# Unit-count bookkeeping for the hi/lo split semaphores of the adjacency ring

A Trainium2 kernel in raw Bass, reviewed for correctness before it was run.

## The reference

~~~python
import numpy as np
import jax
import jax.numpy as jnp
def _softmax(x, axis=-1):
    return jax.nn.softmax(x, axis=axis)
def _gelu(x):
    return jax.nn.gelu(x, approximate=True)
def _silu(x):
    return jax.nn.silu(x)
def _sigmoid(x):
    return jax.nn.sigmoid(x)
def _layernorm(x, axis=-1, eps=1e-05):
    m = jnp.mean(x, axis=axis, keepdims=True)
    v = jnp.var(x, axis=axis, keepdims=True)
    return (x - m) / jnp.sqrt(v + eps)
def _scatter_add(tgt, idx, src, axis=0):
    return tgt.at[idx].add(src)
def _segment_sum(src, seg, n):
    return jax.ops.segment_sum(src, seg, n)
kernel_name = 'mk_adj_resnorm_d2_adj_r2_35a902'
def setup_inputs(seed: int=0):
    np.random.seed(seed)
    _w = jnp.asarray
    def _rec_inputs():
        import jax
        import jax.numpy as jnp
        _gk = jax.random.key(seed)
        x = 7.22e-05 + 1 * jax.random.normal(jax.random.fold_in(_gk, 1), (4096, 256), jnp.float32)
        _w = (1.0 + jnp.arange(4096, dtype=jnp.float32)) ** (-0.5)
        _w = _w / _w.mean()
        _pij = jnp.clip(0.00390625 * _w[:, None] * _w[None, :], 0.0, 1.0)
        _a = jax.random.uniform(jax.random.fold_in(_gk, 2), (4096, 4096)) < _pij
        _a = jnp.logical_or(_a, jnp.eye(4096, dtype=bool))
        _af = _a.astype(jnp.float32)
        _af = _af * jax.random.uniform(jax.random.fold_in(_gk, 3), (4096, 4096), jnp.float32, 0.05, 1)
        adj = _af
        return (x, adj)
    x, adj = _rec_inputs()
    def _L0_gnn_setup():
        import jax, jax.numpy as jnp
        import numpy as np
        N = 8192
        F_IN = 256
        F_OUT = 256
        key = jax.random.key(seed)
        k = jax.random.split(key, 6)
        h = jax.random.normal(k[0], (N, F_IN), dtype=jnp.float32)
        adj = jax.random.uniform(k[1], (N, N), dtype=jnp.float32)
        W_neigh = jax.random.normal(k[2], (F_OUT, F_IN), dtype=jnp.float32) * (1.0 / np.sqrt(F_IN))
        b_neigh = jax.random.normal(k[3], (F_OUT,), dtype=jnp.float32) * 0.01
        W_self = jax.random.normal(k[4], (F_OUT, F_IN), dtype=jnp.float32) * (1.0 / np.sqrt(F_IN))
        b_self = jax.random.normal(k[5], (F_OUT,), dtype=jnp.float32) * 0.01
        return {'h': h, 'adj': adj, 'W_neigh': W_neigh, 'b_neigh': b_neigh, 'W_self': W_self, 'b_self': b_self}
    _L0_gnn_all = _L0_gnn_setup()
    _L0_gnn_in = {k: v for k, v in _L0_gnn_all.items() if k in ('W_neigh', 'b_neigh', 'W_self', 'b_self')}
    del _L0_gnn_all
    def _L1_gnn_setup():
        import jax, jax.numpy as jnp
        import numpy as np
        N = 4096
        DIN = 256
        DOUT = 256
        key = jax.random.key(seed)
        k1, k2, k3 = jax.random.split(key, 3)
        x = jax.random.normal(k1, (N, DIN), dtype=jnp.float32)
        adj = jax.random.uniform(k2, (N, N), dtype=jnp.float32)
        W = jax.random.normal(k3, (DIN, DOUT), dtype=jnp.float32) * (1.0 / np.sqrt(DIN))
        b = jnp.zeros((DOUT,), dtype=jnp.float32)
        return {'x': x, 'adj': adj, 'W': W, 'b': b}
    _L1_gnn_all = _L1_gnn_setup()
    _L1_gnn_in = {k: v for k, v in _L1_gnn_all.items() if k in ('W', 'b')}
    del _L1_gnn_all
    return {'x': x, 'adj': adj, 'L0_gnn_W_neigh': _L0_gnn_in['W_neigh'], 'L0_gnn_b_neigh': _L0_gnn_in['b_neigh'], 'L0_gnn_W_self': _L0_gnn_in['W_self'], 'L0_gnn_b_self': _L0_gnn_in['b_self'], 'L1_gnn_W': _L1_gnn_in['W'], 'L1_gnn_b': _L1_gnn_in['b']}
def reference(x, adj, L0_gnn_W_neigh, L0_gnn_b_neigh, L0_gnn_W_self, L0_gnn_b_self, L1_gnn_W, L1_gnn_b):
    import jax
    import jax.numpy as jnp
    def _L0_gnn_ref(h, adj, W_neigh, b_neigh, W_self, b_self):
        import jax, jax.numpy as jnp
        import numpy as np
        N = 8192
        F_IN = 256
        F_OUT = 256
        deg = jnp.sum(adj, axis=1, keepdims=True) + 1e-05
        adj_norm = adj / deg
        h_neigh = adj_norm @ h
        out = h_neigh @ W_neigh.T + b_neigh + h @ W_self.T + b_self
        return jax.nn.relu(out)
    def _L1_gnn_ref(x, adj, W, b):
        import jax, jax.numpy as jnp
        import numpy as np
        N = 4096
        DIN = 256
        DOUT = 256
        rowsum = adj.sum(axis=1)
        d_inv_sqrt = jnp.where(rowsum > 0, rowsum ** (-0.5), 0.0)
        normalized_adj = d_inv_sqrt[:, None] * adj * d_inv_sqrt[None, :]
        support = normalized_adj @ x
        out = support @ W + b
        return jax.nn.relu(out)
    x = _layernorm(x + _L0_gnn_ref(x, adj, L0_gnn_W_neigh, L0_gnn_b_neigh, L0_gnn_W_self, L0_gnn_b_self), axis=-1)
    x = _layernorm(x + _L1_gnn_ref(x, adj, L1_gnn_W, L1_gnn_b), axis=-1)
    return x
_drawn_inputs = setup_inputs
def setup_inputs(seed=0):
    import zlib
    import numpy as np
    out = dict(_drawn_inputs(seed))
    spreads = {'L1_gnn_b': (0.0, 0.1)}
    factors = {'L0_gnn_b_neigh': 8.0, 'L0_gnn_b_self': 8.0}
    for name, (base, spread) in spreads.items():
        noise = np.random.default_rng([zlib.crc32(name.encode()), seed]).standard_normal(out[name].shape)
        drawn = base * np.exp(spread * noise) if base else spread * noise
        out[name] = jnp.asarray(drawn.astype(out[name].dtype))
    for name, factor in factors.items():
        out[name] = (out[name] * factor).astype(out[name].dtype)
    return out
~~~

## The kernel before

This version passed the check below.

~~~python
import numpy as np
import concourse.bass as bass
from concourse import mybir
from contextlib import ExitStack
N = 4096
F = 256
P = 128
FH = F // P
JT = N // P
IB = 512
NB = N // IB
TB = IB // P
UJ = 2
NU = JT // UJ
UW = UJ * IB
RING = 4
XC = 4
WHOLE = XC // UJ
NXC = JT // XC
ZOWN = JT - TB
EPS_DEG = 1e-5
EPS_NORM = 1e-5
TINY = 1e-35
def build(nc, x_nat, xt_in, adj_in, wn_in, bn_in, ws_in, bs_in, w1_in, b1_in, out):
    f32 = mybir.dt.float32
    f32r = mybir.dt.float32r
    ALU = mybir.AluOpType
    ACT = mybir.ActivationFunctionType
    ctx = ExitStack()
    with ctx:
        def sb(name, shape, dt=f32):
            return ctx.enter_context(nc.sbuf_tensor(name, shape, dt))
        def sem(name):
            return ctx.enter_context(nc.semaphore(name))
        x1_dram = nc.dram_tensor("x1_scratch", [NB, TB, P, F], f32, kind="Internal").ap()
        xs = sb("xs", [P, JT, 2, F], f32r)
        zs = sb("zs", [P, ZOWN, 2, F], f32r)
        raw = sb("raw", [P, RING, UW])
        hi = sb("hi", [P, RING, UW], f32r)
        lo = sb("lo", [P, RING, UW], f32r)
        acc = sb("acc", [P, 2, UW])
        st_hi = sb("st_hi", [P, FH, IB], f32r)
        st_lo = sb("st_lo", [P, FH, IB], f32r)
        xt = sb("xt_sb", [P, FH, IB])
        wn = sb("wn_sb", [P, 2, FH, F], f32r)
        ws = sb("ws_sb", [P, 2, FH, F], f32r)
        w1_hi, w1_lo = xs[:, TB], xs[:, TB + 1]
        res = sb("res", [P, TB, F])
        tt = sb("tt", [P, TB, F])
        bias0 = sb("bias0", [P, F])
        bias1 = sb("bias1", [P, F])
        bias_s = sb("bias_s", [P, F])
        ones = sb("ones", [P, 1])
        free_mark = sb("free_mark", [P, 1])
        root_in = sb("root_in", [P, 2 * TB])
        root = sb("root", [P, 2 * TB])
        inv_root = sb("inv_root", [P, 2 * TB])
        newton = sb("newton", [P, 2 * TB])
        rs = root_in[:, TB:2 * TB]
        rstd = inv_root[:, 0:TB]
        pos = sb("pos", [P, TB])
        rdeg = sb("rdeg", [P, TB])
        d_all = sb("d_all", [P, JT])
        d_cur = sb("d_cur", [P, TB])
        stats = sb("stats", [P, TB, 6])
        mv = sb("mv", [P, TB, 2])
        sums = sb("sums", [P, TB])
        nmean = sb("nmean", [P, TB])
        squares = sb("squares", [P, TB])
        nmr = sb("nmr", [P, TB])
        ps_main = [ctx.enter_context(nc.psum_tensor(f"ps_main{i}", [P, FH, IB], f32)) for i in range(2)]
        ps_epi = ctx.enter_context(nc.psum_tensor("ps_epi", [P, TB, 2 * F], f32))
        raw_full = [sem(f"raw_full{s}") for s in range(RING)]
        x_first_full = sem("x_first_full")
        x_full = [sem(f"x_full{s}") for s in range(2)]
        wn_full, ws_full, w1_full, bias_full = sem("wn_full"), sem("ws_full"), sem("w1_full"), sem("bias_full")
        xt_full, res_full = sem("xt_full"), sem("res_full")
        tt_stored = sem("tt_stored")
        ones_set = sem("ones_set")
        xh_ready, xl_ready = sem("xh_ready"), sem("xl_ready")
        wh_ready, wl_ready = sem("wh_ready"), sem("wl_ready")
        xth_ready, xtl_ready = sem("xth_ready"), sem("xtl_ready")
        h_ready, l_ready, acc_done = sem("h_ready"), sem("l_ready"), sem("acc_done")
        acc_folded = sem("acc_folded")
        unit_done = sem("unit_done")
        sth_ready, stl_ready = sem("sth_ready"), sem("stl_ready")
        rs_summed, rs_copied = sem("rs_summed"), sem("rs_copied")
        tile_done, tile_read = sem("tile_done"), sem("tile_read")
        root_ready, root_taken = sem("root_ready"), sem("root_taken")
        mean_ready, squares_ready = sem("mean_ready"), sem("squares_ready")
        norm_ready = sem("norm_ready")
        d_ready = sem("d_ready")
        x1_ready, zh_ready, z_ready = sem("x1_ready"), sem("zh_ready"), sem("z_ready")
        half_done, y_ready = sem("half_done"), sem("y_ready")
        dve_chain = sem("dve_chain")
        block = ctx.enter_context(nc.Block())
        def slot(u):
            return u % RING
        def is_last(e):
            return isinstance(e, int) and e == NB - 1
        def is_first(b):
            return isinstance(b, int) and b == 0
        def splits(g):
            return g - WHOLE
        def z_tile(t, e):
            if is_last(e):
                return xs[:, t:t + 1]
            return zs[:, bass.ds(e * TB + t, 1)]
        def moving_weight(layer, part, k):
            if layer == 0:
                return wn[:, part, k, :]
            return (w1_lo if part else w1_hi)[:, k, :]
        def stationary(layer, part, jt, f):
            if layer == 0:
                return xs[:, jt, part, f * P:(f + 1) * P]
            src = zs[:, jt] if jt < ZOWN else xs[:, jt - ZOWN]
            return src[:, part, f * P:(f + 1) * P]
        def layers(eng, one_block, last_epilogue):
            for layer in range(2):
                one_block(layer, 0, 0, None if layer == 0 else (0, NB - 1))
                with eng.Fori(1, NB - 1, 2) as b:
                    one_block(layer, b, 1, (layer, b - 1))
                    one_block(layer, b + 1, 0, (layer, b))
                one_block(layer, NB - 1, 1, (layer, NB - 2))
            last_epilogue((1, NB - 1))
        @block.sync
        def _(sp):
            def load_x(c):
                if c >= 2:
                    sp.wait_ge(xl_ready, c - 1)
                if c == 2:
                    sp.wait_ge(unit_done, WHOLE)
                dst = (res, tt)[c % 2]
                sp.dma_start(dst[:, :, :], x_nat[c]).then_inc(x_full[c % 2], 16)
            def load_x_first():
                sp.dma_start(res[:, 0:UJ, :], x_nat[0, :, 0:UJ, :]).then_inc(x_first_full, 16)
            def load_weights():
                sp.dma_start(xt[:, :, 0:F], wn_in).then_inc(wn_full, 16)
                sp.dma_start(xt[:, :, F:2 * F], ws_in).then_inc(ws_full, 16)
                for dst, src in ((bias0, bn_in), (bias_s, bs_in), (bias1, b1_in)):
                    sp.dma_start(dst[:, :], src.rearrange("(a n) -> a n", a=1).to_broadcast([P, F]))\
                      .then_inc(bias_full, 16)
            def load_xt(b, u):
                if u != (6 if is_first(b) else 3):
                    return
                if is_first(b):
                    sp.wait_ge(wl_ready, 2)
                sp.dma_start(xt[:, :, :], xt_in[b]).then_inc(xt_full, 16)
            def load_residual(layer, e):
                if layer == 1:
                    sp.wait_ge(tt_stored, (NB + 1) * 16)
                rows = x_nat[e] if layer == 0 else x1_dram[e].rearrange("t p f -> p t f")
                sp.dma_start(res[:, :, :], rows).then_inc(res_full, 16)
            def one_block(layer, b, parity, epi):
                g0 = b * NU + layer * NB * NU
                for u in range(NU):
                    if epi is None and u == 0:
                        load_x_first()
                    if not (epi is None and u < RING):
                        if epi is None and u - RING < WHOLE:
                            sp.wait_ge(unit_done, u - RING + 1)
                        else:
                            sp.wait_ge(l_ready, splits(g0 + (u - RING + 1)))
                        if layer == 0 or (is_first(b) and u < RING):
                            sp.wait_ge(acc_done, g0 + (u - RING + 1))
                    sp.dma_start(raw[:, slot(u), :], adj_in[b, u]).then_inc(raw_full[slot(u)], 16)
                    if layer == 0:
                        load_xt(b, u)
                    if epi is None:
                        if u == 0:
                            sp.dma_start(res[:, UJ:XC, :], x_nat[0, :, UJ:XC, :]).then_inc(x_full[0], 16)
                        elif u % 2 == 1 and u < NU - 1:
                            load_x((u + 1) // 2)
                        if u == 2:
                            load_weights()
                    elif u == 2:
                        load_residual(*epi)
                        if layer == 1 and is_first(b):
                            sp.dma_start(xt[:, :, 0:F], w1_in).then_inc(w1_full, 16)
            def last_epilogue(epi):
                load_residual(*epi)
                for t in range(TB // 2):
                    sp.wait_ge(y_ready, t + 1)
                    sp.dma_start(out[NB - 1, t], tt[:, t, :]).then_inc(tt_stored, 16)
                sp.wait_ge(tt_stored, (2 * NB + TB) * 16)
            layers(sp, one_block, last_epilogue)
        @block.gpsimd
        def _(pool):
            pool.memset(ones[:, :], 1.0).then_inc(ones_set, 1)
            pool.memset(free_mark[:, :], 0.0).then_inc(tt_stored, 16)
        @block.scalar
        def _(act):
            def split_hi(dst, src):
                return act.activation(dst, src, ACT.Copy)
            def prologue(b, v):
                if v == 9:
                    act.wait_ge(xt_full, (b + 1) * 16)
                    if not is_first(b):
                        act.wait_ge(tile_done, b * TB)
                    split_hi(st_hi[:, :, :], xt[:, :, :]).then_inc(xth_ready, 1)
            def before_unit(n, parity, v):
                if v == 3:
                    act.wait_ge(unit_done, (n + 1) * NU)
                    split_hi(st_hi[:, :, :], ps_main[parity][:, :, :]).then_inc(sth_ready, 1)
            def square_tiles(n, pair):
                act.wait_ge(mean_ready, n * 2 + (pair + 1))
                for t in (2 * pair, 2 * pair + 1):
                    act.activation(ps_epi[:, t, 0:F], tt[:, t, :], ACT.Square, bias=nmean[:, t:t + 1],
                                   accum_out=squares[:, t:t + 1]).then_inc(squares_ready, 1)
            def norm_tile(n, t):
                if t == 0:
                    act.wait_ge(norm_ready, n + 1)
                act.activation(tt[:, t, :], tt[:, t, :], ACT.Identity, bias=nmr[:, t:t + 1],
                               scale=rstd[:, t:t + 1]).then_inc(x1_ready, 1)
            def z_hi(n, e, t):
                act.wait_ge(x1_ready, n * TB + (t + 1))
                act.activation(z_tile(t, e)[:, 0, 0, :], tt[:, t, :], ACT.Copy,
                               scale=d_cur[:, t:t + 1]).then_inc(zh_ready, 1)
            def after_unit(layer, e, v):
                n = e + layer * NB
                if v in (8, 10):
                    square_tiles(n, v // 2 - 4)
                if v == 11:
                    act.wait_ge(root_ready, n + 1)
                    m = 2 * TB if layer == 0 else TB
                    act.activation(root[:, 0:m], root_in[:, 0:m], ACT.Sqrt).then_inc(root_taken, 1)
                if v == 13:
                    norm_tile(n, 0)
                    norm_tile(n, 1)
                    if layer == 0:
                        z_hi(n, e, 0)
                if v == 14:
                    norm_tile(n, 2)
                    norm_tile(n, 3)
                    if layer == 0:
                        z_hi(n, e, 1)
                if v == 15:
                    if layer == 0:
                        z_hi(n, e, 2)
                        z_hi(n, e, 3)
                    act.wait_ge(x1_ready, (n + 1) * TB)
                    dst = (x1_dram if layer == 0 else out)[e]
                    act.dma_start(dst.rearrange("t p f -> p t f"), tt[:, :, :]).then_inc(tt_stored, 16)
            def one_block(layer, b, parity, epi):
                g0 = b * NU + layer * NB * NU
                k0 = b * (NU // RING) + layer * NB * (NU // RING)
                for u in range(NU):
                    if epi is None:
                        if u % 2 == 0:
                            c = u // 2
                            if c == 0:
                                act.wait_ge(x_first_full, 16)
                            act.wait_ge(x_full[c % 2], 16 * (c // 2 + 1))
                            split_hi(xs[:, c * XC:(c + 1) * XC, 0, :], (res, tt)[c % 2][:, :, :])\
                                .then_inc(xh_ready, 1)
                        if u == 5:
                            act.wait_ge(wn_full, 16)
                            split_hi(wn[:, 0], xt[:, :, 0:F]).then_inc(wh_ready, 1)
                            act.wait_ge(ws_full, 16)
                            split_hi(ws[:, 0], xt[:, :, F:2 * F]).then_inc(wh_ready, 1)
                    else:
                        before_unit(epi[1] + epi[0] * NB, 1 - parity, u)
                        if layer == 1 and is_first(b) and u == 6:
                            act.wait_ge(w1_full, 16)
                            split_hi(w1_hi, xt[:, :, 0:F]).then_inc(wh_ready, 1)
                    if layer == 0:
                        prologue(b, u)
                    if epi is None and u < WHOLE:
                        continue
                    act.wait_ge(raw_full[slot(u)], (k0 + (u // RING + 1)) * 16)
                    if not (epi is None and u < RING):
                        act.wait_ge(unit_done, g0 + (u - RING + 1))
                    split_hi(hi[:, slot(u), :], raw[:, slot(u), :]).then_inc(h_ready, 1)
                    if epi is not None:
                        after_unit(*epi, u)
            def last_epilogue(epi):
                for f in range(FH):
                    act.wait_ge(half_done, f + 1)
                    split_hi(st_hi[:, f, :], ps_main[1][:, f, :]).then_inc(sth_ready, 1)
                act.wait_ge(root_ready, 2 * NB)
                act.activation(root[:, 0:TB], root_in[:, 0:TB], ACT.Sqrt).then_inc(root_taken, 1)
                act.wait_ge(norm_ready, 2 * NB)
                for t in range(TB // 2, TB):
                    act.activation(tt[:, t, :], tt[:, t, :], ACT.Identity, bias=nmr[:, t:t + 1],
                                   scale=rstd[:, t:t + 1]).then_inc(x1_ready, 1)
                for i, t in enumerate(range(TB // 2, TB)):
                    act.wait_ge(x1_ready, (2 * NB - 1) * TB + i + 1)
                    act.dma_start(out[NB - 1, t], tt[:, t, :]).then_inc(tt_stored, 16)
            layers(act, one_block, last_epilogue)
        LINKS = (4 + 2 * TB + 4, 1 + TB + 4)
        @block.vector
        def _(dve):
            links = [0, 0]
            def link(ins):
                links[0] += 1
                return ins.then_inc(dve_chain, 1)
            def linked(but=0):
                dve.wait_ge(dve_chain, links[1] + links[0] - but)
            def split_lo(dst, src, hi_part):
                return dve.tensor_tensor(dst, src, hi_part.bitcast(f32), ALU.subtract)
            def prologue(b, v, p):
                if (v, p) == (9, 1):
                    dve.wait_ge(xth_ready, b + 1)
                    split_lo(st_lo[:, :, :], xt[:, :, :], st_hi[:, :, :]).then_inc(xtl_ready, 1)
            def begin(layer, e):
                links[0], links[1] = 0, e * LINKS[layer] + (NB * LINKS[0] if layer else 0)
            def degrees(e, p):
                if p == 0:
                    dve.wait_ge(rs_summed, e + 1)
                    link(dve.tensor_copy(rs, ps_epi[:, TB - 1, 0:TB]))
                if p == 1:
                    linked()
                    link(dve.tensor_scalar(rdeg[:, :], rs, EPS_DEG, None, ALU.add))
                    dve.tensor_scalar(pos[:, :], rs, 0.0, None, ALU.is_gt).then_inc(rs_copied, 1)
                if p == 2:
                    linked()
                    link(dve.reciprocal(rdeg[:, :], rdeg[:, :]))
                    link(dve.tensor_scalar(rs, rs, TINY, None, ALU.max))
            def scale_product(layer, n, t):
                dve.wait_ge(tile_done, n * TB + (t + 1))
                if t == 0:
                    dve.wait_ge(tt_stored, (n + 1) * 16)
                    linked()
                ins = dve.scalar_tensor_tensor(
                    out=tt[:, t, :], in0=ps_epi[:, t, 0:F], scalar=(rdeg, d_cur)[layer][:, t:t + 1],
                    in1=(bias0, bias1)[layer][:, :], op0=ALU.mult, op1=ALU.add)
                if layer == 0:
                    link(ins)
                else:
                    ins.then_inc(tile_read, 1)
            def add_self(n, t):
                linked()
                dve.tensor_tensor(tt[:, t, :], ps_epi[:, t, F:2 * F], tt[:, t, :], ALU.add)\
                   .then_inc(tile_read, 1)
            def add_residual(n, t):
                if t == 0:
                    dve.wait_ge(res_full, (n + 1) * 16)
                dve.wait_ge(tile_read, n * TB + (t + 1))
                link(dve.scalar_tensor_tensor(out=tt[:, t, :], in0=tt[:, t, :], scalar=0.0, in1=res[:, t, :],
                                              op0=ALU.max, op1=ALU.add, accum_out=sums[:, t:t + 1]))
            def negate_means(pair):
                linked()
                at = slice(2 * pair, 2 * pair + 2)
                dve.tensor_scalar(nmean[:, at], sums[:, at], -1.0 / F, None, ALU.mult).then_inc(mean_ready, 1)
            def root_argument(n):
                dve.wait_ge(squares_ready, (n + 1) * TB)
                dve.tensor_scalar(root_in[:, 0:TB], squares[:, :], 1.0 / F, EPS_NORM, ALU.mult, ALU.add)\
                   .then_inc(root_ready, 1)
            def newton_step(layer, n, step):
                m = 2 * TB if layer == 0 else TB
                r, q, a = inv_root[:, 0:m], newton[:, 0:m], root_in[:, 0:m]
                if step == 0:
                    dve.wait_ge(root_taken, n + 1)
                    link(dve.reciprocal(r, root[:, 0:m]))
                if step == 1:
                    linked()
                    link(dve.scalar_tensor_tensor(out=q, in0=a, scalar=-0.5, in1=r, op0=ALU.mult, op1=ALU.mult))
                if step == 2:
                    linked()
                    link(dve.tensor_tensor(q, q, r, ALU.mult))
                if step == 3:
                    linked()
                    link(dve.scalar_tensor_tensor(out=r, in0=q, scalar=1.5, in1=r, op0=ALU.add, op1=ALU.mult))
            def norm_scales(layer, e):
                linked()
                if layer == 0:
                    r_sum = inv_root[:, TB:2 * TB]
                    dve.tensor_tensor(d_cur[:, :], r_sum, pos[:, :], ALU.mult).then_inc(d_ready, 1)
                    dve.tensor_tensor(d_all[:, bass.ds(e * TB, TB)], r_sum, pos[:, :], ALU.mult)
                dve.tensor_tensor(nmr[:, :], nmean[:, :], rstd, ALU.mult).then_inc(norm_ready, 1)
            def z_lo(n, e, t):
                dve.wait_ge(zh_ready, n * TB + (t + 1))
                z = z_tile(t, e)
                dve.scalar_tensor_tensor(out=z[:, 0, 1, :], in0=tt[:, t, :], scalar=d_cur[:, t:t + 1],
                                         in1=z[:, 0, 0, :].bitcast(f32), op0=ALU.mult,
                                         op1=ALU.subtract).then_inc(z_ready, 1)
            def epilogue(layer, e, parity, v, p):
                n = e + layer * NB
                if (v, p) == (0, 0):
                    begin(layer, e)
                if (v, p) == (0, 1) and layer == 0:
                    dve.wait_ge(acc_done, (e + 1) * NU)
                    a = acc[:, parity, :]
                    dve.tensor_tensor(a[:, 0:IB], a[:, 0:IB], a[:, IB:UW], ALU.add).then_inc(acc_folded, 1)
                if (v, p) == (3, 0):
                    dve.wait_ge(sth_ready, n + 1)
                    split_lo(st_lo[:, :, :], ps_main[parity][:, :, :], st_hi[:, :, :]).then_inc(stl_ready, 1)
                if v == 4 and layer == 0:
                    degrees(e, p)
                if (v, p) == (4, 0) and layer == 1:
                    link(dve.tensor_copy(d_cur[:, :], d_all[:, bass.ds(e * TB, TB)]))
                if 5 <= v < 5 + TB:
                    if p == 0:
                        scale_product(layer, n, v - 5)
                    if p == 1 and layer == 0:
                        add_self(n, v - 5)
                    if p == 2:
                        add_residual(n, v - 5)
                if v in (7, 9) and p == 1:
                    negate_means((v - 7) // 2)
                if (v, p) == (11, 0):
                    root_argument(n)
                if (v, p) == (11, 2):
                    newton_step(layer, n, 0)
                if v == 12:
                    newton_step(layer, n, p + 1)
                if (v, p) == (13, 0):
                    norm_scales(layer, e)
                if v == 15 and layer == 0:
                    z_lo(n, e, p)
                    if p == 2:
                        z_lo(n, e, 3)
            def one_block(layer, b, parity, epi):
                g0 = b * NU + layer * NB * NU
                def place(u, p):
                    if epi is not None:
                        epilogue(*epi, 1 - parity, u, p)
                    if layer == 0:
                        prologue(b, u, p)
                for u in range(NU):
                    if epi is None:
                        if u % 2 == 0:
                            c = u // 2
                            at = slice(c * XC, (c + 1) * XC)
                            dve.wait_ge(xh_ready, c + 1)
                            split_lo(xs[:, at, 1, :], (res, tt)[c % 2][:, :, :], xs[:, at, 0, :])\
                                .then_inc(xl_ready, 1)
                        if u == 5:
                            for i, (w, cols) in enumerate(((wn, slice(0, F)), (ws, slice(F, 2 * F)))):
                                dve.wait_ge(wh_ready, i + 1)
                                split_lo(w[:, 1], xt[:, :, cols], w[:, 0]).then_inc(wl_ready, 1)
                        if u == 7:
                            dve.wait_ge(bias_full, 48)
                            dve.tensor_tensor(bias0[:, :], bias0[:, :], bias_s[:, :], ALU.add)
                    elif layer == 1 and is_first(b) and u == 6:
                        dve.wait_ge(wh_ready, 3)
                        split_lo(w1_lo, xt[:, :, 0:F], w1_hi).then_inc(wl_ready, 1)
                    place(u, 0)
                    if epi is None and u < WHOLE:
                        dve.wait_ge(raw_full[slot(u)], 16)
                    else:
                        dve.wait_ge(h_ready, splits(g0 + (u + 1)))
                        split_lo(lo[:, slot(u), :], raw[:, slot(u), :], hi[:, slot(u), :]).then_inc(l_ready, 1)
                    place(u, 1)
                    if layer == 0:
                        a = acc[:, parity, :]
                        if u == 0:
                            dve.tensor_copy(a, raw[:, slot(u), :]).then_inc(acc_done, 1)
                        else:
                            dve.wait_ge(acc_done, g0 + u)
                            dve.tensor_tensor(a, a, raw[:, slot(u), :], ALU.add).then_inc(acc_done, 1)
                    place(u, 2)
                assert epi is None or links[0] == LINKS[epi[0]], links
            def last_epilogue(epi):
                layer, e = epi
                n = e + layer * NB
                begin(layer, e)
                link(dve.tensor_copy(d_cur[:, :], d_all[:, e * TB:(e + 1) * TB]))
                for f in range(FH):
                    dve.wait_ge(sth_ready, n + 1 + f)
                    split_lo(st_lo[:, f, :], ps_main[1][:, f, :], st_hi[:, f, :]).then_inc(stl_ready, 1)
                for t in range(TB + 2):
                    if t < TB:
                        scale_product(layer, n, t)
                    if 1 <= t <= TB:
                        add_residual(n, t - 1)
                    if t >= 2:
                        linked(but=1)
                        link(dve.bn_stats(stats[:, t - 2, :], tt[:, t - 2, :]))
                linked()
                for t in range(TB):
                    last = dve.bn_aggr(mv[:, t, :], stats[:, t, :])
                link(last)
                linked()
                dve.tensor_scalar(root_in[:, 0:TB], mv[:, :, 1], EPS_NORM, None, ALU.add).then_inc(root_ready, 1)
                for step in range(4):
                    newton_step(layer, n, step)
                linked()
                dve.scalar_tensor_tensor(out=nmr[:, :], in0=mv[:, :, 0], scalar=-1.0, in1=rstd,
                                         op0=ALU.mult, op1=ALU.mult).then_inc(norm_ready, 1)
                dve.wait_ge(norm_ready, 2 * NB)
                for t in range(TB // 2):
                    dve.tensor_scalar(tt[:, t, :], tt[:, t, :], rstd[:, t:t + 1], nmr[:, t:t + 1],
                                      ALU.mult, ALU.add).then_inc(y_ready, 1)
            layers(dve, one_block, last_epilogue)
        @block.tensor
        def _(pe):
            def product(ps, rows, weight):
                passes = [(st_hi, 0), (st_hi, 1), (st_lo, 0)]
                for k in range(FH):
                    for q, (st, part) in enumerate(passes):
                        last = pe.matmul(ps, st[:, k, rows], weight(part, k),
                                         start=(k == 0 and q == 0), stop=(k == FH - 1 and q == 2))
                return last
            def prologue(b, u):
                if 9 <= u < 9 + TB:
                    t = u - 9
                    if t == 0:
                        pe.wait_ge(wl_ready, 2)
                        pe.wait_ge(xtl_ready, b + 1)
                    product(ps_epi[:, t, F:2 * F], slice(t * P, (t + 1) * P), lambda part, k: ws[:, part, k, :])
            def epilogue(layer, e, parity, u):
                n = e + layer * NB
                if u == 0 and layer == 0:
                    pe.wait_ge(acc_folded, e + 1)
                    pe.wait_ge(ones_set, 1)
                    for t in range(TB):
                        last = pe.matmul(ps_epi[:, TB - 1, t:t + 1], acc[:, parity, t * P:(t + 1) * P],
                                         ones[:, :], start=True, stop=True)
                    last.then_inc(rs_summed, 1)
                if 1 <= u < 1 + TB:
                    t = u - 1
                    if t == 0:
                        pe.wait_ge(stl_ready, n + 1)
                    if t == TB - 1 and layer == 0:
                        pe.wait_ge(rs_copied, e + 1)
                    product(ps_epi[:, t, 0:F], slice(t * P, (t + 1) * P),
                            lambda part, k: moving_weight(layer, part, k)).then_inc(tile_done, 1)
            def one_block(layer, b, parity, epi):
                g0 = b * NU + layer * NB * NU
                ps = ps_main[parity]
                for u in range(NU):
                    if epi is None and u < WHOLE:
                        pe.wait_ge(x_full[0] if u else x_first_full, 16)
                        pe.wait_ge(raw_full[slot(u)], 16)
                        for f, q in [(f, q) for f in range(FH) for q in range(UJ)]:
                            jt = u * UJ + q
                            last = pe.matmul(ps[:, f, :], res[:, jt, f * P:(f + 1) * P],
                                             raw[:, slot(u), q * IB:(q + 1) * IB], start=(jt == 0), stop=False)
                        last.then_inc(unit_done, 1)
                        continue
                    if epi is None and u % 2 == 0:
                        pe.wait_ge(xl_ready, u // 2 + 1)
                    if layer == 1 and epi[0] == 0:
                        pe.wait_ge(z_ready, UJ * (u + 1))
                    if layer == 1 and epi[0] == 1 and isinstance(epi[1], int) is False and u == 0:
                        pe.wait_ge(wl_ready, 3)
                    pe.wait_ge(l_ready, splits(g0 + (u + 1)))
                    ends = layer == 1 and is_last(b) and u == NU - 1
                    for f, q in [(f, q) for f in range(FH) for q in range(UJ)]:
                        jt = u * UJ + q
                        cols = slice(q * IB, (q + 1) * IB)
                        for i, (part, mov) in enumerate(((0, hi), (0, lo), (1, hi))):
                            last = pe.matmul(ps[:, f, :], stationary(layer, part, jt, f), mov[:, slot(u), cols],
                                             start=(jt == 0 and i == 0), stop=(jt == JT - 1 and i == 2))
                        if ends and q == UJ - 1:
                            last.then_inc(half_done, 1)
                    if not ends:
                        last.then_inc(unit_done, 1)
                    if epi is not None:
                        epilogue(*epi, 1 - parity, u)
                    if layer == 0:
                        prologue(b, u)
            def last_epilogue(epi):
                n = 2 * NB - 1
                passes = [(st_hi, 0), (st_hi, 1), (st_lo, 0)]
                for k in range(FH):
                    pe.wait_ge(stl_ready, n + 1 + k)
                    for t in range(TB):
                        for q, (st, part) in enumerate(passes):
                            last = pe.matmul(ps_epi[:, t, 0:F], st[:, k, t * P:(t + 1) * P],
                                             moving_weight(1, part, k),
                                             start=(k == 0 and q == 0), stop=(k == FH - 1 and q == 2))
                        if k == FH - 1:
                            last.then_inc(tile_done, 1)
            layers(pe, one_block, last_epilogue)
def kernel(x, adj, L0_gnn_W_neigh, L0_gnn_b_neigh, L0_gnn_W_self, L0_gnn_b_self, L1_gnn_W, L1_gnn_b):
    import concourse.bacc as bacc
    from concourse.bass_utils import run_bass_kernel_spmd
    as_np = np.asarray
    x, adj = as_np(x), as_np(adj)
    def contraction_rows(w):
        return np.ascontiguousarray(w.reshape(FH, P, F).transpose(1, 0, 2))
    arrays = {
        "x_nat": np.ascontiguousarray(x.reshape(NB, TB, P, F).transpose(0, 2, 1, 3)),
        "xt": np.ascontiguousarray(x.T.reshape(FH, P, NB, IB).transpose(2, 1, 0, 3)),
        "adj_t": np.ascontiguousarray(adj.T.reshape(NU, UJ, P, NB, IB).transpose(3, 0, 2, 1, 4))
                   .reshape(NB, NU, P, UW),
        "wn": contraction_rows(as_np(L0_gnn_W_neigh).T),
        "bn": as_np(L0_gnn_b_neigh),
        "ws": contraction_rows(as_np(L0_gnn_W_self).T),
        "bs": as_np(L0_gnn_b_self),
        "w1": contraction_rows(as_np(L1_gnn_W)),
        "b1": as_np(L1_gnn_b),
    }
    nc = bacc.Bacc("TRN2", target_bir_lowering=False, num_devices=1)
    args = [nc.dram_tensor(name, a.shape, mybir.dt.from_np(a.dtype), kind="ExternalInput").ap()
            for name, a in arrays.items()]
    out = nc.dram_tensor("out", (NB, TB, P, F), mybir.dt.float32, kind="ExternalOutput").ap()
    build(nc, *args, out)
    r = run_bass_kernel_spmd(nc, [arrays], core_ids=[0])
    return r.results[0]["out"].reshape(N, F)
~~~

## The change

The first two adjacency units are multiplied whole and never split, so `h_ready` and `l_ready` lag the global unit index by `WHOLE`, and every wait had to correct for it through `splits()`. The change seeds both semaphores with `WHOLE` from GpSimd at kernel start, using tiny memsets as carriers in the way `tt_stored` was already seeded. All waits can then be written directly as the unit index plus one, and the helper goes away.

~~~diff
--- before.py
+++ after.py
@@ -50,9 +50,9 @@
         bias0 = sb("bias0", [P, F])
         bias1 = sb("bias1", [P, F])
         bias_s = sb("bias_s", [P, F])
         ones = sb("ones", [P, 1])
-        free_mark = sb("free_mark", [P, 1])
+        marks = sb("marks", [P, 3])
         root_in = sb("root_in", [P, 2 * TB])
         root = sb("root", [P, 2 * TB])
         inv_root = sb("inv_root", [P, 2 * TB])
         newton = sb("newton", [P, 2 * TB])
@@ -99,10 +99,8 @@
         def is_last(e):
             return isinstance(e, int) and e == NB - 1
         def is_first(b):
             return isinstance(b, int) and b == 0
-        def splits(g):
-            return g - WHOLE
         def z_tile(t, e):
             if is_last(e):
                 return xs[:, t:t + 1]
             return zs[:, bass.ds(e * TB + t, 1)]
@@ -159,9 +157,9 @@
                     if not (epi is None and u < RING):
                         if epi is None and u - RING < WHOLE:
                             sp.wait_ge(unit_done, u - RING + 1)
                         else:
-                            sp.wait_ge(l_ready, splits(g0 + (u - RING + 1)))
+                            sp.wait_ge(l_ready, g0 + (u - RING + 1))
                         if layer == 0 or (is_first(b) and u < RING):
                             sp.wait_ge(acc_done, g0 + (u - RING + 1))
                     sp.dma_start(raw[:, slot(u), :], adj_in[b, u]).then_inc(raw_full[slot(u)], 16)
                     if layer == 0:
@@ -186,9 +184,11 @@
             layers(sp, one_block, last_epilogue)
         @block.gpsimd
         def _(pool):
             pool.memset(ones[:, :], 1.0).then_inc(ones_set, 1)
-            pool.memset(free_mark[:, :], 0.0).then_inc(tt_stored, 16)
+            pool.memset(marks[:, 0:1], 0.0).then_inc(tt_stored, 16)
+            pool.memset(marks[:, 1:2], 0.0).then_inc(h_ready, WHOLE)
+            pool.memset(marks[:, 2:3], 0.0).then_inc(l_ready, WHOLE)
         @block.scalar
         def _(act):
             def split_hi(dst, src):
                 return act.activation(dst, src, ACT.Copy)
@@ -438,9 +438,9 @@
                     place(u, 0)
                     if epi is None and u < WHOLE:
                         dve.wait_ge(raw_full[slot(u)], 16)
                     else:
-                        dve.wait_ge(h_ready, splits(g0 + (u + 1)))
+                        dve.wait_ge(h_ready, g0 + (u + 1))
                         split_lo(lo[:, slot(u), :], raw[:, slot(u), :], hi[:, slot(u), :]).then_inc(l_ready, 1)
                     place(u, 1)
                     if layer == 0:
                         a = acc[:, parity, :]
@@ -534,9 +534,9 @@
                     if layer == 1 and epi[0] == 0:
                         pe.wait_ge(z_ready, UJ * (u + 1))
                     if layer == 1 and epi[0] == 1 and isinstance(epi[1], int) is False and u == 0:
                         pe.wait_ge(wl_ready, 3)
-                    pe.wait_ge(l_ready, splits(g0 + (u + 1)))
+                    pe.wait_ge(l_ready, g0 + (u + 1))
                     ends = layer == 1 and is_last(b) and u == NU - 1
                     for f, q in [(f, q) for f in range(FH) for q in range(UJ)]:
                         jt = u * UJ + q
                         cols = slice(q * IB, (q + 1) * IB)
~~~

## The check

The check is the build for the chip, then a run in the instruction-level simulator with its race detector on. The run must end, and the outputs must be finite and agree with the reference within bounds. The ways it can end:

A. it passes
B. a data race: two accesses to the same memory (SBUF, PSUM or DRAM) that nothing orders, a PSUM bank conflict among them
C. a semaphore race: a wait that different increments can meet, or an increment or clear that is not ordered with a wait and can change what the wait sees
D. deadlock or hang: instructions wait on each other for ever, whether the build finds the cycle, the simulator stops, or the run times out
E. NaN or inf turns up in an output or on the way
F. wrong values: finite, but they differ from the reference by more than the check allows
G. a read of memory that was never written or still holds another tile's data, or an access out of bounds
H. the build refuses the kernel: no space, an operand or instruction that the hardware rules do not allow, or a check of the builder such as low-precision accumulation
I. the chip stops the program with an error

## The review, before the run

**Totals.** `WHOLE = XC // UJ = 2`. ScalarE and VectorE each skip u = 0 and 1 of the first block, so each posts 2·8·16 − 2 = 254 increments. With the seed both semaphores end at 256, and the last wait is 240 + 15 + 1 = 256. The unseeded `unit_done` and its waits are unchanged. Values above 255 are not new: `tt_stored` already reaches 320 and each `raw_full` 1024.

**Individual waits.**
- VectorE at u = 2 waits `h_ready >= 3`, which is seed 2 plus the first split.
- In block 0, SP at u = 6 waits `l_ready >= 3`, which is unit 2's low part.
- In block 1 at u = 0, SP waits 16 − 3 = 13, which is seed 2 plus the eleven splits of units 2..12.

All three equal the old waits shifted by two. All four former uses of `splits` were changed, and no caller remains.

**Data safety.** The seed is one increment of 2. `h_ready >= g+1` therefore means at least g−1 ScalarE increments whether or not the seed has landed, which covers unit g. The same holds for `l_ready`. A late seed can only delay a consumer, so `hi`, `lo` and `raw` gain no data race, and the values are unchanged.

**Marks buffer.** `marks` is [P, 3], and three memsets write disjoint columns that nobody reads. It costs 8 bytes more per partition than `free_mark`. A compute increment other than 1 was already accepted, with 16 on `tt_stored`.

**Deadlock.** The GpSimd memsets wait on nothing, so the seeds always arrive. No cycle is added.

**Least trustworthy: two unordered producers on one semaphore.** `h_ready` is now raised by GpSimd, `pool.memset(marks[:, 1:2], 0.0).then_inc(h_ready, WHOLE)`, and by ScalarE, `split_hi(hi[:, slot(u), :], ...).then_inc(h_ready, 1)`. ScalarE never waits for the seed.

Can VectorE's first wait, `h_ready >= 3`, be met without the seed? That needs three ScalarE increments, from u = 2, 3 and 4:
- u = 2 and 3 need only loaded `raw`, the second x chunk and the preceding splits.
- u = 4 needs `x_full[0] >= 32`. SP issues that load after `xl_ready >= 1` and `unit_done >= 2`.
- u = 4 also needs the second fill of slot 0, which SP issues after `unit_done >= 1` and `acc_done >= 1`.
- VectorE posts `xl_ready` 1 and `acc_done` 1 at u = 0, before it reaches the wait at u = 2. PE posts `unit_done` 1 and 2 from the whole-precision units, which need neither `hi` nor `lo`.

So nothing holds ScalarE's third increment behind that wait. The wait can be met by {seed, first split} or by {first three splits}. In real time the seed lands long before the first DMA completes, but no semaphore says so.

`l_ready` is built the same way: `pool.memset(marks[:, 2:3], 0.0).then_inc(l_ready, WHOLE)` is unordered with VectorE's increments. PE's first wait of 3 can in principle be met by different sets too.

**Why the older seed is different.** For `tt_stored`, VectorE's `dve.wait_ge(tt_stored, (n + 1) * 16)` at n = 0 precedes everything that leads to the first store. Only the memset can meet 16, and every later increment is ordered after it. SP's final wait of 320 needs every increment, so only one set meets it. The new seeds have no such gate, so the old kernel's pass does not vouch for them.

The ambiguity is harmless to the numbers, but a detector that requires each wait to identify its increments should object. It passes if the detector follows only the observed arrival order or proves the result benign.

Numerics, PSUM banks, layouts and DMA shapes are untouched.

Chances: A 24, B 3, C 68, D 1, E 0.5, F 1, G 0.5, H 1.5, I 0.5.

Forecast: C.

## The result

The version failed with a semaphore race.

~~~text
SemaphoreRace: Activation (I-863) increments semaphore 121:h_ready from 4 to 5 and is not ordered after DVE (I-1778)'s wait for it >= 3, which can be met by Pool (I-846) (incremented it to 2) and also by this update: on hardware the wait may pass after either.
~~~

## The repair

A later version passed the same check. Against the failing version:

~~~diff
--- before.py
+++ after.py
@@ -139,7 +139,7 @@
                     sp.dma_start(dst[:, :], src.rearrange("(a n) -> a n", a=1).to_broadcast([P, F]))\
                       .then_inc(bias_full, 16)
             def load_xt(b, u):
-                if u != (6 if is_first(b) else 3):
+                if u != (8 if is_first(b) else 3):
                     return
                 if is_first(b):
                     sp.wait_ge(wl_ready, 2)
@@ -169,7 +169,7 @@
                             sp.dma_start(res[:, UJ:XC, :], x_nat[0, :, UJ:XC, :]).then_inc(x_full[0], 16)
                         elif u % 2 == 1 and u < NU - 1:
                             load_x((u + 1) // 2)
-                        if u == 2:
+                        if u == 4:
                             load_weights()
                     elif u == 2:
                         load_residual(*epi)
@@ -186,8 +186,6 @@
         def _(pool):
             pool.memset(ones[:, :], 1.0).then_inc(ones_set, 1)
             pool.memset(marks[:, 0:1], 0.0).then_inc(tt_stored, 16)
-            pool.memset(marks[:, 1:2], 0.0).then_inc(h_ready, WHOLE)
-            pool.memset(marks[:, 2:3], 0.0).then_inc(l_ready, WHOLE)
         @block.scalar
         def _(act):
             def split_hi(dst, src):
@@ -253,7 +251,7 @@
                             act.wait_ge(x_full[c % 2], 16 * (c // 2 + 1))
                             split_hi(xs[:, c * XC:(c + 1) * XC, 0, :], (res, tt)[c % 2][:, :, :])\
                                 .then_inc(xh_ready, 1)
-                        if u == 5:
+                        if u == 7:
                             act.wait_ge(wn_full, 16)
                             split_hi(wn[:, 0], xt[:, :, 0:F]).then_inc(wh_ready, 1)
                             act.wait_ge(ws_full, 16)
@@ -286,6 +284,8 @@
                 for i, t in enumerate(range(TB // 2, TB)):
                     act.wait_ge(x1_ready, (2 * NB - 1) * TB + i + 1)
                     act.dma_start(out[NB - 1, t], tt[:, t, :]).then_inc(tt_stored, 16)
+            act.wait_ge(ones_set, 1)
+            act.activation(marks[:, 1:2], ones[:, :], ACT.Copy).then_inc(h_ready, WHOLE)
             layers(act, one_block, last_epilogue)
         LINKS = (4 + 2 * TB + 4, 1 + TB + 4)
         @block.vector
@@ -425,11 +425,11 @@
                             dve.wait_ge(xh_ready, c + 1)
                             split_lo(xs[:, at, 1, :], (res, tt)[c % 2][:, :, :], xs[:, at, 0, :])\
                                 .then_inc(xl_ready, 1)
-                        if u == 5:
+                        if u == 7:
                             for i, (w, cols) in enumerate(((wn, slice(0, F)), (ws, slice(F, 2 * F)))):
                                 dve.wait_ge(wh_ready, i + 1)
                                 split_lo(w[:, 1], xt[:, :, cols], w[:, 0]).then_inc(wl_ready, 1)
-                        if u == 7:
+                        if u == 8:
                             dve.wait_ge(bias_full, 48)
                             dve.tensor_tensor(bias0[:, :], bias0[:, :], bias_s[:, :], ALU.add)
                     elif layer == 1 and is_first(b) and u == 6:
@@ -482,6 +482,7 @@
                 for t in range(TB // 2):
                     dve.tensor_scalar(tt[:, t, :], tt[:, t, :], rstd[:, t:t + 1], nmr[:, t:t + 1],
                                       ALU.mult, ALU.add).then_inc(y_ready, 1)
+            dve.memset(marks[:, 2:3], 0.0).then_inc(l_ready, WHOLE)
             layers(dve, one_block, last_epilogue)
         @block.tensor
         def _(pe):
~~~

## Which parts matter

Each of these was run through the same check:

- the repair without its part at lines 142 to 142 (from `if u != (6 if is_first(b) else 3):`) of the failing version: passed the check
- the repair without its part at lines 172 to 172 (from `if u == 2:`) of the failing version: passed the check
- the repair without its part at lines 428 to 428 (from `if u == 5:`) of the failing version: passed the check
- only the part of the repair at lines 189 to 256 (from `pool.memset(marks[:, 1:2], 0.0).then_inc(h_ready, WHOLE)`) of the failing version: deadlocked ("DeadlockException: Deadlock detected! / simulate(): machine quiescent with 52 timeline(s) still parked — deadlock: /   core 0 I-1786: parked on SemWait { wait: SyncWait { sync_type: semaphore, id: 121, ant_name: Some("h_ready"), wait_mode: sem_ge_imm, wait_value: Some(5), wait_reg: None }, receive_overhead_ns: 7 }")
- only the part of the repair at lines 289 to 289 (from `layers(act, one_block, last_epilogue)`) of the failing version: failed with a data race ("RaceCondition: Single-core race (core 0) / WRITE(marks) without proper synchronization with prior op WRITE(marks) which is Pool instruction #7, but this WRITE is only synchronized with Pool instructions through #5. / Prior Instruction I-846 :  PL Memset out=[dt.float32@marks_set+1:[[3, 128], [1, 1]]] mode=Const constant=0  update:S[h_ready]+=2")
- only the part of the repair at lines 432 to 485 (from `if u == 7:`) of the failing version: failed with a data race ("RaceCondition: Single-core race (core 0) / WRITE(marks) without proper synchronization with prior op WRITE(marks) which is DVE instruction #1, but this WRITE is only synchronized with DVE instructions through #0. / Prior Instruction I-1768 : DVE Memset out=[dt.float32@marks_set+2:[[3, 128], [1, 1]]] mode=Const constant=0  update:S[l_ready]+=2")

## Why

**The fault.** The change gave `h_ready` a second producer that nothing orders against the first. GpSimd raises it by two with `pool.memset(marks[:, 1:2], 0.0).then_inc(h_ready, WHOLE)`. ScalarE raises it by one per split unit with `split_hi(hi[:, slot(u), :], raw[:, slot(u), :]).then_inc(h_ready, 1)`, and never waits for the seed.

**The arithmetic.** VectorE's first wait on it is `dve.wait_ge(h_ready, g0 + (u + 1))` at u = 2 of the first block, so >= 3. In the simulated run Pool brought the count to 2. ScalarE's splits at u = 2, 3 and 4 then made it 3, 4 and 5, so the increment "from 4 to 5" is the one at u = 4.

Take the seed away and that same increment makes the count 3. The wait can therefore be met by seed plus first split, or by three splits with no seed.

The second set is reachable because nothing holds the u = 4 split behind VectorE's wait at u = 2:
- `raw` slot 0 is refilled after `unit_done >= 1` and `acc_done >= 1`.
- x chunk 2 is loaded after `xl_ready >= 1` and `unit_done >= 2`.
- VectorE posts its share of these at u = 0. TensorE's two whole units need no split.

Hence the tool's "not ordered after DVE (I-1778)'s wait for it >= 3".

**What removes it.** Three places act together. The two Pool seeds are deleted. ScalarE issues its own seed, `act.activation(marks[:, 1:2], ones[:, :], ACT.Copy).then_inc(h_ready, WHOLE)`, before its loops. VectorE does the same with `dve.memset(marks[:, 2:3], 0.0).then_inc(l_ready, WHOLE)`.

Each semaphore now has one producer, seed first in its program order, so a given count always names the same increments. This cures the ambiguity. The new `act.wait_ge(ones_set, 1)` orders the read of `ones` after its memset.

**What the partial runs show.**
- Only the part at lines 189 to 256 removes both seeds, adds none, and moves ScalarE's weight split to u = 7. By the code, VectorE posts `l_ready` at u = 2 and 3 and then parks at u = 4 on `h_ready >= 5`. ScalarE has posted for units 2 to 5, and its next post, at u = 6, needs `raw` slot 2 refilled. SP, at its u = 6, holds that refill behind `l_ready >= 3`, which needs VectorE's u = 4. The parked wait in the tool's message carries the value 5.
- Only the part at line 289 leaves two writers of `marks[:, 1:2]`, Pool and ScalarE. The `ones_set` wait covers Pool only up to an earlier memset, hence the data race.
- Only the part at lines 432 to 485 leaves two writers of `marks[:, 2:3]`. The message names the VectorE memset as the earlier write. By the code the other is Pool's.

So adding the new seeds must go together with deleting the old ones.

**What was not needed, taken one at a time.** The repair passes without its change at line 142 (`load_xt` moved to u = 8), at line 172 (`load_weights` at u = 4) or at line 428 (VectorE's weight split at u = 7). Each was left out singly.

**Not settled.** ScalarE's weight split moved to u = 7 and the bias add moved to u = 8 were not isolated. The seed move with no rescheduling at all was not run. `l_ready` is built the same way, and TensorE's wait of 3 at u = 2 looks equally ambiguous, but the message shown names only `h_ready`.

## On a chip

By the code, probably only the checker objects: with or without the seed, `h_ready >= g + 1` implies at least g − 1 ScalarE increments, which covers unit g, and the same count holds for `l_ready`, so a late seed can only delay a consumer. No chip run is shown.

## The review in hindsight

The review was right. The deciding step was to ask whether `h_ready >= 3` could be met without the seed, and then to follow what ScalarE's third increment needs: "So nothing holds ScalarE's third increment behind that wait." The tool names that very increment, 4 to 5, and that wait.

The comparison with `tt_stored` also held up. It explained why a seed of the same form had passed before, so the earlier pass was not taken as cover for the new seeds.

There is one small slip. "All four former uses of `splits` were changed" miscounts: the diff changes three waits, in SP, VectorE and TensorE, and removes the definition. The conclusion that no caller remains is still correct.

## What to carry to other kernels

When a change adds an increment from another engine to a semaphore, such as a seed, take the first waits and ask whether the older producer alone could reach the count, and whether anything holds its later increments behind the wait. If not, the wait has two possible sets of increments, and the checker can refuse it even when every value would be right. The repair that passed issues each seed from the one engine that does the counting (ScalarE or VectorE here), first in its program order. The Trainium skill's "DMA: Bandwidth & Descriptors" describes a harmful relative: with two DMAs in flight on one semaphore, the later one's early completions can fill the count before the earlier one's data has landed.
